# A change to a kernel

A Trainium2 kernel in Tile for eight cores. Each change is traced through the code before it is run; then its result is given, and at the end why.

## The inputs

From the reference program:

~~~python
kernel_name = 'mk_vit_tower_d1_tok_img512_r4_0fbce1'
~~~

The reference program's inputs, by name, type and shape, before any split over the cores:

~~~text
x: bfloat16 [16, 128, 60, 108]
L0_tok_W: bfloat16 [128, 6272]
L0_tok_b: bfloat16 [128]
L0_attn_qkv_w: bfloat16 [384, 128]
L0_attn_qkv_b: bfloat16 [384]
L0_attn_out_w: bfloat16 [128, 128]
L0_attn_out_b: bfloat16 [128]
L0_ffn_ln1_g: bfloat16 [128]
L0_ffn_ln1_b: bfloat16 [128]
L0_ffn_Wq: bfloat16 [128, 128]
L0_ffn_bq: bfloat16 [128]
L0_ffn_Wk: bfloat16 [128, 128]
L0_ffn_bk: bfloat16 [128]
L0_ffn_Wv: bfloat16 [128, 128]
L0_ffn_bv: bfloat16 [128]
L0_ffn_Wo: bfloat16 [128, 128]
L0_ffn_bo: bfloat16 [128]
L0_ffn_gate_W: bfloat16 [128, 8]
L0_ffn_gate_b: bfloat16 [8]
L0_ffn_W1: bfloat16 [8, 128, 512]
L0_ffn_b1: bfloat16 [8, 512]
L0_ffn_W2: bfloat16 [8, 512, 128]
L0_ffn_b2: bfloat16 [8, 128]
~~~

## The kernel

This version passes the check below. Parts that the changes do not touch are left out, as marked.

~~~python
import numpy as np
import concourse.bass as bass
import concourse.tile as tile
from concourse import mybir
from concourse.masks import make_identity
F32 = mybir.dt.float32
BF16 = mybir.dt.bfloat16
F16 = mybir.dt.float16
ALU = mybir.AluOpType
ACTF = mybir.ActivationFunctionType
AX = mybir.AxisListType
T = 720
H = 8
NCH = 6
SAFE = 4800.0
CH = [128, 128, 128, 128, 128, 80]
GQ = [(0, 256), (256, 256), (512, 208)]
def input_shard_spec():
    return {"x": (("core_a", "core_b", "hbm"), None, None, None)}
def _rope_tables():
    inv = (1.0 / 10000.0 ** (np.arange(0, 16, 2, dtype=np.float32) / np.float32(16))).astype(np.float32)
    pos = np.zeros(T, np.float32)
    for c in range(4):
        pos[c * 128:(c + 1) * 128] = (c // 2) * 256 + np.arange(128) * 2 + c % 2
    pos[512:] = np.arange(512, 720)
    ang = pos[None, :] * inv[:, None]
    return np.tile(np.cos(ang), (16, 1)).astype(np.float32), np.tile(np.sin(ang), (16, 1)).astype(np.float32)
class Kern:
    def __init__(self, tc, ins, outs):
        self.tc, self.nc, self.ins, self.outs = tc, tc.nc, ins, outs
    def setup(self):
        nc, ins, cp = self.nc, self.ins, self.const
        self.idf = cp.tile([128, 128], F32, name="idf")
        make_identity(nc, self.idf[:])
        self.idb = cp.tile([128, 128], BF16, name="idb")
        self.idh = cp.tile([128, 128], F16, name="idh")
        nc.vector.tensor_copy(self.idb[:], self.idf[:])
        nc.vector.tensor_copy(self.idh[:], self.idf[:])
        self.neghalf = cp.tile([128, NCH], F32, name="neghalf")
        nc.vector.memset(self.neghalf[:], -0.5)
        self.ones0 = cp.tile([128, 128], BF16, name="ones0")
        nc.vector.memset(self.ones0[:], 0.0)
        nc.vector.memset(self.ones0[0:1, :], 1.0)
        self.x_sb = [self.big.tile([128, 60, 108], BF16, name=f"x{b}", tag=f"x{b}") for b in range(2)]
        self.wraw = self.big.tile([128, 6272], BF16, name="wraw", tag="bigA0")
        W, x = ins["L0_tok_W"], ins["x"]
        for lo, hi in ((0, 2096), (2096, 4192), (4192, 6272)):
            nc.sync.dma_start(out=self.wraw[:, lo:hi], in_=W[:, lo:hi])
        for lo, hi in ((0, 32), (32, 60)):
            nc.sync.dma_start(out=self.x_sb[0][:, lo:hi, :], in_=x[0, :, lo:hi, :])
        self.nq = cp.tile([128, 4, 8], F32, name="nq")
        self.nk = cp.tile([128, 4, 8], F32, name="nk")
        nc.gpsimd.memset(self.nq[:], 0.0)
        nc.gpsimd.memset(self.nk[:], 0.0)
        self.okint = cp.tile([1, 1], mybir.dt.int32, name="okint")
        self.hmb = cp.tile([128, 8], BF16, name="hmb")
        rows = cp.tile([40, 128], BF16, name="rows")
# ... lines 58 to 60 left out
        self.qkvw = qkvw = cp.tile([128, 4, 128], BF16, name="qkvw")
        q.dma_start(out=qkvw[:, 0:3, :], in_=ins["L0_attn_qkv_w"][:, :].rearrange("(a p) c -> p a c", p=128))
        q.dma_start(out=qkvw[:, 3, :], in_=ins["L0_attn_out_w"][:, :])
        q.dma_start(out=rows[32:33, :], in_=ins["L0_tok_b"][:].unsqueeze(0))
        q.dma_start(out=rows[33:35, :], in_=ins["L0_attn_qkv_b"][0:256].rearrange("(a p) -> a p", p=128))
        q.dma_start(out=rows[35:36, :], in_=ins["L0_ffn_bq"][:].unsqueeze(0))
        q.dma_start(out=rows[36:37, :], in_=ins["L0_ffn_ln1_g"][:].unsqueeze(0))
        q.dma_start(out=rows[37:38, :], in_=ins["L0_ffn_ln1_b"][:].unsqueeze(0))
        q.dma_start(out=rows[0:32, :], in_=ins["L0_ffn_b1"][:, :].rearrange("e (j p) -> (e j) p", p=128))
        cosd, sind = _rope_tables()
        hmd = np.kron(np.eye(8), np.ones((16, 1)))
        self.tab = cp.tile([128, 2 * T + 16], F32, name="tab")
        nc.sync.dma_start(out=self.tab[:], in_=nc.inline_tensor(np.concatenate([cosd, sind, hmd, np.tile(np.arange(8, 0, -1), (128, 1))], 1).astype(np.float32), name="rope_tab")[:, :])
        self.cos, self.sin, self.hm = self.tab[:, 0:T], self.tab[:, T:2 * T], self.tab[:, 2 * T:2 * T + 8]
        self.w8 = self.tab[:, 2 * T + 8:2 * T + 16]
        for lo, hi in ((0, 32), (32, 60)):
            nc.sync.dma_start(out=self.x_sb[1][:, lo:hi, :], in_=x[1, :, lo:hi, :])
        brow = cp.tile([128, 5, 128], BF16, name="brow")
        nc.vector.memset(brow[:], 0.0)
        q.dma_start(out=brow[0:1, 0, :], in_=ins["L0_attn_qkv_b"][256:384].unsqueeze(0))
        q.dma_start(out=brow[0:1, 1, :], in_=ins["L0_attn_out_b"][:].unsqueeze(0))
        q.dma_start(out=brow[0:1, 2, :], in_=ins["L0_ffn_bv"][:].unsqueeze(0))
        q.dma_start(out=brow[0:1, 3, :], in_=ins["L0_ffn_bo"][:].unsqueeze(0))
        q.dma_start(out=brow[0:1, 4, 0:8], in_=ins["L0_ffn_gate_b"][:].unsqueeze(0))
        self.brow = brow
        w2 = cp.tile([128, 4, 128], BF16, name="w2nd")
        for i, n in enumerate(("Wq", "Wk", "Wv", "Wo")):
            nc.sync.dma_start(out=w2[:, i, :], in_=ins["L0_ffn_" + n][:, :])
        self.w2 = w2
        self.gateW = cp.tile([128, 8], BF16, name="gateW")
        nc.sync.dma_start(out=self.gateW[:], in_=ins["L0_ffn_gate_W"][:, :])
        self.b2p = cp.tile([128, 128], BF16, name="b2p")
        nc.vector.memset(self.b2p[:], 0.0)
        nc.sync.dma_start(out=self.b2p[0:8, :], in_=ins["L0_ffn_b2"][:, :])
        self.W1 = cp.tile([128, 8, 512], BF16, name="W1")
        self.W2 = cp.tile([128, 8, 4, 128], BF16, name="W2")
        nc.sync.dma_start(out=self.W1[:], in_=ins["L0_ffn_W1"][:, :, :].rearrange("e p f -> p e f"))
        nc.sync.dma_start(out=self.W2[:], in_=ins["L0_ffn_W2"][:, :, :].rearrange("e (j p) d -> p e j d", p=128))
        self.wT = self.big.tile([128, 49, 128], BF16, name="wTok")
        self.vA = [[cp.tile([128, NCH, H, 17], F16, name=f"vA{b}{l}") for l in range(2)] for b in range(2)]
        self.mpad = [cp.tile([128, NCH, 128], F16, name=f"mpad{b}") for b in range(2)]
        self.mv = [[cp.tile([128, NCH, 2], F32, name=f"mv{b}{l}") for l in range(3)] for b in range(2)]
        for b in range(2):
            for l in range(2):
                nc.gpsimd.memset(self.vA[b][l][:], 1.0)
            nc.gpsimd.memset(self.mpad[b][:], 0.0)
            for l in range(3):
                nc.gpsimd.memset(self.mv[b][l][:], 1.0)
    def setup2(self):
        nc, ins, cp, rows, qkvw = self.nc, self.ins, self.const, self.rows, self.qkvw
        ps = self.ms([128, 40], BF16)
        nc.tensor.transpose(ps[:, :], rows[:, :], self.idb[0:40, 0:40])
        self.cols = cp.tile([128, 40], F32, name="cols")
        nc.vector.tensor_copy(self.cols[:], ps[:])
        nc.vector.tensor_copy(self.hmb[:], self.hm)
        ps = self.ms([128, 4, 128], BF16)
        for i in range(4):
            nc.tensor.transpose(ps[:, i, :], qkvw[:, i, :], self.idb[:])
        wT = cp.tile([128, 6, 128], BF16, name="wT1")
        nc.vector.tensor_scalar(wT[:, 0, :], ps[:, 0, :], 0.25, None, ALU.mult)
        nc.vector.tensor_copy(wT[:, 1:4, :], ps[:, 1:4, :])
        rI = cp.tile([128, 128], BF16, name="rI")
        def rot(dst, src):
            d = dst.rearrange("p (g r f) -> p g r f", r=2, f=4)
            s = src.rearrange("p (g r f) -> p g r f", r=2, f=4)
            nc.vector.tensor_scalar(d[:, :, 0, :], s[:, :, 1, :], -1.0, None, ALU.mult)
            nc.vector.tensor_copy(d[:, :, 1, :], s[:, :, 0, :])
# ... lines 128 to 131 left out
        qb = cp.tile([128, 2], BF16, name="qb16")
        nc.vector.tensor_scalar(qb[:, 0:1], self.cols[:, 33:34], 0.25, None, ALU.mult)
        nc.vector.tensor_copy(qb[:, 1:2], self.cols[:, 34:35])
        ps = self.ms([128, 2], F32)
        nc.tensor.matmul(ps[:, :], lhsT=rI[:, :], rhs=qb[:, :], start=True, stop=True)
        self.qkb = cp.tile([128, 4], F32, name="qkb")
        nc.vector.tensor_copy(self.qkb[:, 0:2], qb[:, :])
        nc.vector.tensor_copy(self.qkb[:, 2:4], ps[:, :])
    def ms(self, shape, dt):
        if self.boot:
            return self.pss.tile(shape, dt, name="msb", tag="sc")
        return self.psm.tile(shape, dt, name="ms", tag="ms")
    def tick(self, budget):
        live = 0
        for ent in list(self.hi):
            if ent[1] is None and live >= 3:
                continue
            if ent[1]:
                ent[1] -= 1
            else:
                try:
                    ent[1] = next(ent[0])
                except StopIteration:
                    self.hi.remove(ent)
                    continue
            live += ent[1] is not None
        self.credit = min(self.credit + budget, budget)
        while self.credit > 0 and self.lo:
            try:
                self.credit -= next(self.lo[0])
            except StopIteration:
                self.lo.pop(0)
    def need(self, key, budget=0.8):
        while key not in self.done:
            assert self.hi or self.lo, key
            self.tick(budget)
    def copy(self, out, in_, l):
        if l == 0:
            self.nc.scalar.copy(out, in_)
        else:
            self.nc.vector.tensor_copy(out, in_)
    def tok_w(self, g):
        nc = self.nc
        v = self.wraw[:].rearrange("p (c k) -> p k c", k=49)
        ps = self.ms([128, 7, 128], BF16)
        for i in range(7):
            nc.tensor.transpose(ps[:, i, :], v[:, g * 7 + i, :], self.idb[:])
        eng = nc.scalar.copy if g % 2 == 0 else nc.vector.tensor_copy
        eng(self.wT[:, g * 7:(g + 1) * 7, :], ps[:])
    def conv(self, b):
        nc = self.nc
        h0T = self.one.tile([128, T], F32, name="h0T", tag=f"h0T{b}")
        self.h0T[b] = h0T
        gs = [3, 0, 1, 2, 4, 5, 6]
        order = [24] + [g * 7 + i for g in gs for i in range(7) if g * 7 + i != 24]
        for hf in range(2):
            if b == 0 and hf == 1:
                ps = self.psa.tile([128, 10, 36], F32, name="cv0", tag="av")
            else:
                ps = self.psc.tile([128, 10, 36], F32, name="cv", tag="cv")
            for i, kk in enumerate(order):
                if b == 0 and hf == 0 and i % 7 == 0:
                    if i == 0:
                        self.tok_w(gs[0])
                    if i < 42:
                        self.tok_w(gs[i // 7 + 1])
                    else:
                        self.setup2()
                kh, kw = divmod(kk, 7)
                lo = max(10 * hf, 1 if kh < 3 else 0)
                hi = min(10 * hf + 9, (62 - kh) // 3)
                wl = 1 if kw < 3 else 0
                wh = min(35, (110 - kw) // 3)
                nh, nw = hi - lo + 1, wh - wl + 1
                r0, c0 = 3 * lo + kh - 3, 3 * wl + kw - 3
                rhs = self.x_sb[b][:, r0:r0 + 3 * (nh - 1) + 1:3, c0:c0 + 3 * (nw - 1) + 1:3]
                nc.tensor.matmul(ps[:, lo - 10 * hf:hi + 1 - 10 * hf, wl:wh + 1], lhsT=self.wT[:, kk, :], rhs=rhs,
                                 start=(i == 0), stop=(i == 48))
                if i < 48:
                    yield 0.153
            flat = ps[:].rearrange("p a b -> p (a b)")
            def evac(dst, lo, hi, two):
                i = flat[:, lo:hi]
                if two:
                    i = i.rearrange("p (t c) -> p t c", c=2)
                if True:
                    nc.scalar.activation(dst, i, ACTF.Identity, bias=self.cols[:, 32:33])
                else:
                    nc.vector.tensor_scalar(dst, i, self.cols[:, 32:33], None, ALU.add)
            g1 = h0T[:, 256:512].rearrange("p (c t) -> p t c", c=2)
            if hf == 0:
                evac(h0T[:, 0:256].rearrange("p (c t) -> p t c", c=2), 0, 256, True)
                self.done.add(("h0T", b, 0))
                evac(g1[:, 0:52, :], 256, 360, True)
            else:
                evac(g1[:, 52:128, :], 0, 152, True)
                evac(h0T[:, 512:720], 152, 360, False)
                self.done.update({("h0T", b, 1), ("h0T", b, 2)})
            yield 0.153 if b == 0 else 2.0
    def front0(self, b, g):
        nc = self.nc
        while ("h0T", b, g) not in self.done:
            yield None
        yield 1
        ps = self.ms([128, 2, 128], F32)
        for i in range(2):
            c = 2 * g + i
            nc.tensor.transpose(ps[0:CH[c], i, :], self.h0T[b][:, c * 128:c * 128 + CH[c]], self.idf[:])
        h0 = self.h0[b]
        if g < 2:
            self.copy(h0[:, 2 * g:2 * g + 2, :], ps[:], 0)
        else:
            self.copy(h0[:, 4, :], ps[:, 0, :], 0)
            self.copy(h0[0:80, 5, :], ps[0:80, 1, :], 0)
        yield from self.front(b, 0, g, h0)
    def front(self, b, l, g, src):
        nc = self.nc
        mv = self.mv[b][l]
        cs = [2 * g, 2 * g + 1]
        q0, nq = GQ[g]
        sl = slice(q0, q0 + nq)
        st = self.work.tile([128, 2, 6], F32, name="bnst", tag="bnst")
        for i, c in enumerate(cs):
            nc.vector.bn_stats(st[0:CH[c], i, :], src[0:CH[c], c, :])
            nc.vector.bn_aggr(mv[0:CH[c], c, :], st[0:CH[c], i, :])
        ve = self.work.tile([128, 2], F32, name="ve", tag="ve")
        nc.vector.tensor_scalar(ve[:], mv[:, 2 * g:2 * g + 2, 1], 1e-5, None, ALU.add)
        rs = self.work.tile([128, 2], F32, name="rs", tag="rs")
        nc.gpsimd.tensor_tensor(out=rs[:], in0=ve[:], in1=self.neghalf[:, 0:2], op=ALU.pow)
        if l == 1:
            a = self.x2[b]
            aa = [a[:, c, :] for c in cs]
        else:
            a = self.work.tile([128, 2, 128], F16, name="a", tag="a", bufs=3)
            aa = [a[:, i, :] for i in range(2)]
        for i, c in enumerate(cs):
            n = CH[c]
            nc.vector.tensor_scalar(aa[i][0:n, :], src[0:n, c, :], mv[0:n, c, 0:1], rs[0:n, i:i + 1], ALU.subtract, ALU.mult)
        yield 3
        ps = self.ms([128, 256], F16)
        for i, c in enumerate(cs):
            n = CH[c]
            nc.tensor.transpose(ps[:, i * 128:i * 128 + n], aa[i][0:n, :], self.idh[0:n, 0:n])
        if l == 2:
            aT = self.tT[b]
            nc.vector.tensor_scalar(aT[:, sl], ps[:, 0:nq], self.cols[:, 36:37], self.cols[:, 37:38], ALU.mult, ALU.add)
            self.done.add(("front", b, l, g))
            return
        aT = self.work.tile([128, 256], F16, name="aT", tag="aT", bufs=3)
        self.copy(aT[:, 0:nq], ps[:, 0:nq], l)
        yield 0
        if l == 0:
            sq, sk = yield from self.qk1(b, g, aT, sl, nq)
        else:
            sq, sk = yield from self.qk2(b, g, aT, sl, nq)
        w, bi = (self.wT1[:, 2, :], 0) if l == 0 else (self.w2[:, 2, :], 2)
        vA = self.vA[b][l]
        ps = self.ms([128, 2, 128], F32)
        for i, c in enumerate(cs):
            n = CH[c]
            nc.tensor.matmul(ps[0:n, i, :], lhsT=aT[:, i * 128:i * 128 + n], rhs=w, start=(i == 0), stop=False, skip_group_check=True)
            nc.tensor.matmul(ps[0:n, i, :], lhsT=self.ones0[:, 0:n], rhs=self.brow[:, bi, :], start=False, stop=True, skip_group_check=True)
        pv = ps[:].rearrange("p c (h d) -> p c h d", h=H)
        if g < 2:
            self.copy(vA[:, 2 * g:2 * g + 2, :, 0:16], pv, l)
        else:
            self.copy(vA[:, 4, :, 0:16], pv[:, 0], l)
            self.copy(vA[0:80, 5, :, 0:16], pv[0:80, 1], l)
        yield 1
        self.done.add(("front", b, l, g))
        if not self.fb:
            yield 3
            self.norms(b, l, g, sq, sk)
    def masks(self, b, l, k, sl, nq):
        kM = self.kM[b][l]
        for h in range(H):
            m = self.hm[:, h:h + 1]
            if b + l == 0 and h < 3:
                self.nc.scalar.activation(kM[:, h, sl], k[:, 0:nq], ACTF.Copy, scale=m)
            elif h < 5:
                self.nc.vector.tensor_scalar(kM[:, h, sl], k[:, 0:nq], m, None, ALU.mult)
            else:
                self.nc.gpsimd.tensor_scalar(kM[:, h, sl], k[:, 0:nq], m, 1.0, ALU.mult, ALU.mult)
    def square(self, x, nm):
        if self.fb:
            return None
        t = self.work.tile([128, 256], BF16, name=nm, tag=nm, bufs=3)
        self.nc.gpsimd.tensor_tensor(out=t[:, 0:x.shape[-1]], in0=x, in1=x, op=ALU.mult)
        return t
    def norms(self, b, l, g, sq, sk):
        nc = self.nc
        ps = self.ms([128, 2, 2, 8], F32)
        for i in range(2):
            n = CH[2 * g + i]
            for j, t in enumerate((sq, sk)):
                nc.tensor.matmul(ps[0:n, i, j, :], lhsT=t[:, i * 128:i * 128 + n], rhs=self.hmb[:], start=(i + j == 0), stop=True, skip_group_check=True)
        for i in range(2):
            n = CH[2 * g + i]
            for j, t in enumerate((self.nq, self.nk)):
                o = t[0:n, 2 * b + l, :]
                nc.vector.tensor_tensor(out=o, in0=o, in1=ps[0:n, i, j, :], op=ALU.max)
        self.done.add(("norm", b, l, g))
    def bound(self):
        nc, work = self.nc, self.work
        while any(("norm", b, l, g) not in self.done for b in range(2) for l in range(2) for g in range(3)):
            yield None
        yield 1
        ps = self.ms([32, 2, 128], F32)
        for j, t in enumerate((self.nq, self.nk)):
            nc.tensor.transpose(ps[:, j, :], t[:].rearrange("p a h -> p (a h)"), self.idf[:])
        r = work.tile([32, 2], F32, name="br", tag="br", bufs=1)
        nc.vector.tensor_reduce(r[:], ps[:], axis=AX.X, op=ALU.max)
        ok = work.tile([32, 1], F32, name="bk", tag="bk", bufs=1)
        nc.vector.tensor_tensor(out=ok[:], in0=r[:, 0:1], in1=r[:, 1:2], op=ALU.mult)
        nc.vector.tensor_scalar(ok[:], ok[:], SAFE, None, ALU.is_le)
        yield 2
        ps = self.ms([1, 32], F32)
        nc.tensor.transpose(ps[:, :], ok[:, :], self.idf[0:32, 0:32])
        f = work.tile([1, 1], F32, name="bf", tag="bf", bufs=1)
        nc.vector.tensor_reduce(f[:], ps[:], axis=AX.X, op=ALU.min)
        nc.vector.tensor_copy(self.okint[:], f[:])
        self.done.add("bound")
    def qk1(self, b, g, aT, sl, nq):
        nc = self.nc
        for qk in (1, 0):
# ... lines 357 to 359 left out
            u = self.work.tile([128, 256], F32, name="ru", tag="ru")
            w = self.work.tile([128, 256], F32, name="rw", tag="rw")
# ... lines 362 to 366 left out
            else:
                k = self.work.tile([128, 256], F16, name="k", tag="k")
                nc.vector.tensor_tensor(out=k[:, 0:nq], in0=u[:, 0:nq], in1=w[:, 0:nq], op=ALU.add)
                self.masks(b, 0, k, sl, nq)
                sk = self.square(k[:, 0:nq], "sk")
            yield 0
        return sq, sk
    def qk2(self, b, g, aT, sl, nq):
        nc = self.nc
        p = self.ms([128, 2, 256], F32)
        nc.tensor.matmul(p[:, 0, 0:nq], lhsT=self.w2[:, 1, :], rhs=aT[:, 0:nq], start=True, stop=True, skip_group_check=True)
        nc.tensor.matmul(p[:, 1, 0:nq], lhsT=self.w2[:, 0, :], rhs=aT[:, 0:nq], start=False, stop=True, skip_group_check=True)
        k = self.work.tile([128, 256], F16, name="k", tag="k")
        nc.vector.tensor_copy(k[:, 0:nq], p[:, 0, 0:nq])
        self.masks(b, 1, k, sl, nq)
        sk = self.square(k[:, 0:nq], "sk")
        nc.vector.tensor_scalar(self.q[b][1][:, sl], p[:, 1, 0:nq], self.cols[:, 35:36], 0.25, ALU.add, ALU.mult)
        sq = self.square(self.q[b][1][:, sl], "sq")
        yield 0
        return sq, sk
    def attn(self, b, l):
        nc = self.nc
        q, kM, vA = self.q[b][l], self.kM[b][l], self.vA[b][l]
        for g, (q0, nq) in enumerate(GQ):
            self.need(("front", b, l, g))
            self.boot = False
            av = [None]
            for kc in range(NCH):
                self.need(("front", b, l, kc // 2))
                n = CH[kc]
                for hg in range(2):
                    sc = self.pss.tile([128, 2, 512], F32, name="sc", tag="sc")
                    for i in range(4):
                        nc.tensor.matmul(sc[0:n, i // 2, (i % 2) * nq:(i % 2) * nq + nq], lhsT=kM[:, hg * 4 + i, kc * 128:kc * 128 + n],
                                         rhs=q[:, q0:q0 + nq], start=(i % 2 == 0), stop=True, skip_group_check=True)
                    E = self.epool.tile([128, 2, 512], BF16, name="E", tag="E")
                    nc.scalar.activation(E[0:n, :, 0:2 * nq], sc[0:n, :, 0:2 * nq], ACTF.Exp)
                    self.pend.append((kc + hg == 0, lambda E=E, kc=kc, hg=hg, g=g, nq=nq, av=av: self.av(b, l, g, nq, kc, hg, E, vA, av)))
                    for _ in range(2):
                        if len(self.pend) > (4 if self.pend[0][0] else 2):
                            self.pend.pop(0)[1]()
                    self.tick(self.budget)
    def av(self, b, l, g, nq, kc, hg, E, vA, avl):
        nc = self.nc
        if avl[0] is None:
            avl[0] = self.psa.tile([128, 2, H, 17], F32, name="av", tag="av")
# ... lines 413 to 423 left out
        R = self.work.tile([128, 2, H], F32, name="R", tag="R")
        at = self.work.tile([128, 2, 128], F16, name="at", tag="at", bufs=3)
        groups = [(128, slice(0, 2))] if nq == 256 else [(128, slice(0, 1)), (80, slice(1, 2))]
        ac = self.work.tile([128, 2, H, 17], F32, name="ac", tag="ac")
# ... lines 428 to 435 left out
    def safe_attn(self, b, l):
        nc = self.nc
        q, kM, vA = self.q[b][l], self.kM[b][l], self.vA[b][l]
        for g, (q0, nq) in enumerate(GQ):
            at = self.work.tile([128, 2, 128], F16, name="at", tag="at", bufs=3)
            for qc in range(2):
                n = min(128, nq - 128 * qc)
                o = q0 + 128 * qc
                av = self.psa.tile([128, H, 17], F32, name="av", tag="av")
                for h in range(H):
                    sc = self.pss.tile([128, 2, 512], F32, name="sc", tag="sc")
                    for hf in range(2):
                        nc.tensor.matmul(sc[0:n, hf, 0:360], lhsT=q[:, o:o + n], rhs=kM[:, h, hf * 360:hf * 360 + 360], start=True, stop=True)
                    mx = self.work.tile([128, 1], F32, name="smx", tag="smx")
                    nc.vector.tensor_reduce(mx[0:n], sc[0:n, :, 0:360], axis=AX.XY, op=ALU.max)
                    nc.vector.tensor_scalar(mx[0:n], mx[0:n], -1.0, None, ALU.mult)
                    E = self.epool.tile([128, 2, 512], BF16, name="E", tag="E")
# ... lines 453 to 457 left out
                    P = self.epool.tile([128, NCH, 128], BF16, name="P", tag="E")
                    nc.vector.tensor_copy(P[:, 0:5, 0:n], pt[:, 0:5, 0:n])
                    nc.vector.tensor_copy(P[0:80, 5, 0:n], pt[0:80, 5, 0:n])
                    for c in range(NCH):
                        nc.tensor.matmul(av[0:n, h, :], lhsT=P[0:CH[c], c, 0:n], rhs=vA[0:CH[c], c, h, :], start=(h == 0 and c == 0), stop=(c == NCH - 1), skip_group_check=True)
                R = self.work.tile([128, H], F32, name="sR", tag="sR")
                nc.vector.reciprocal(R[0:n], av[0:n, :, 16])
                nc.vector.tensor_tensor(out=at[0:n, qc, :].rearrange("p (h d) -> p h d", h=H), in0=av[0:n, :, 0:16],
                                        in1=R[0:n, :].unsqueeze(2).to_broadcast([n, H, 16]), op=ALU.mult)
            groups = [(128, slice(0, 2))] if nq == 256 else [(128, slice(0, 1)), (80, slice(1, 2))]
            self.hi.append([self.post(b, l, g, nq, at, groups), 0])
            while self.hi:
                self.tick(0)
    def fallback(self, mine):
        self.fb = True
        self.done = {k for k in self.done if not (k[0] == "front" and k[2] > 0 or k[0] == "gate")}
        for l in range(2):
            for b in range(2):
                self.safe_attn(b, l)
        for b in range(2):
            self.hi.append([self.gate(b), None])
            while self.hi:
                self.tick(0)
        self.moe(0, mine[0])
        while self.pend:
            self.pend.pop(0)[1]()
    def post(self, b, l, g, nq, at, groups):
        nc = self.nc
        nqc = [128, nq - 128]
        wo, bi, res, dst = (self.wT1[:, 3, :], 1, self.h0[b], self.h1[b]) if l == 0 else (self.w2[:, 3, :], 3, self.x2[b], self.y[b])
        pt = self.ms([128, 256], F16)
        for qc in range(2):
            nc.tensor.transpose(pt[:, qc * 128:qc * 128 + nqc[qc]], at[0:nqc[qc], qc, :], self.idh[0:nqc[qc], 0:nqc[qc]])
        aT = self.work.tile([128, 256], F16, name="atT", tag="atT", bufs=3)
        nc.vector.tensor_copy(aT[:, 0:nq], pt[:, 0:nq])
        yield 0
        po = self.ms([128, 2, 128], F32)
        for qc in range(2):
            n = nqc[qc]
            nc.tensor.matmul(po[0:n, qc, :], lhsT=aT[:, qc * 128:qc * 128 + n], rhs=wo, start=(qc == 0), stop=False, skip_group_check=True)
            nc.tensor.matmul(po[0:n, qc, :], lhsT=self.ones0[:, 0:n], rhs=self.brow[:, bi, :], start=False, stop=True, skip_group_check=True)
        for n, s in groups:
            d = slice(2 * g + s.start, 2 * g + s.stop)
            nc.vector.tensor_tensor(out=dst[0:n, d, :], in0=po[0:n, s, :], in1=res[0:n, d, :], op=ALU.add)
        yield from self.front(b, l + 1, g, dst)
    def gate(self, b):
        nc, tT, h1 = self.nc, self.tT[b], self.h1[b]
        while any(("front", b, 2, g) not in self.done for g in range(3)):
            yield None
        yield 1
        lg = self.ms([128, NCH, 8], F32)
        for c in range(NCH):
            n = CH[c]
            nc.tensor.matmul(lg[0:n, c, :], lhsT=tT[:, c * 128:c * 128 + n], rhs=self.gateW[:], start=(c == 0), stop=False, skip_group_check=True)
            nc.tensor.matmul(lg[0:n, c, :], lhsT=self.ones0[:, 0:n], rhs=self.brow[:, 4, 0:8], start=False, stop=True, skip_group_check=True)
        ls = self.work.tile([128, NCH, 8], F32, name="ls", tag="ls")
        nc.vector.memset(ls[:], 0.0)
        nc.vector.tensor_copy(ls[:, 0:5, :], lg[:, 0:5, :])
        nc.vector.tensor_copy(ls[0:80, 5, :], lg[0:80, 5, :])
        mx = self.work.tile([128, NCH], F32, name="mx", tag="mx")
        nc.vector.tensor_reduce(mx[:], ls[:], axis=AX.X, op=ALU.max)
        d = self.work.tile([128, NCH, 8], F32, name="gd", tag="gd")
        nc.vector.tensor_tensor(out=d[:], in0=ls[:], in1=mx[:].unsqueeze(2).to_broadcast([128, NCH, 8]), op=ALU.subtract)
        ex = self.work.tile([128, NCH, 8], F32, name="ex", tag="ex")
        nc.scalar.activation(ex[:], d[:], ACTF.Tanh, scale=0.5)
        dn = self.work.tile([128, NCH, 8], F32, name="dn", tag="dn")
# ... lines 524 to 526 left out
        gs = self.work.tile([128, NCH], F32, name="gs", tag="gs")
        nc.vector.tensor_reduce(gs[:], ex[:], axis=AX.X, op=ALU.add)
        gw = self.work.tile([128, NCH], F32, name="gw", tag="gw")
        nc.vector.reciprocal(gw[:], gs[:])
        oh = self.work.tile([128, NCH, 8], F32, name="oh", tag="oh")
        nc.vector.tensor_scalar(oh[:], d[:], 0.0, None, ALU.is_ge)
        w8 = self.w8.unsqueeze(1).to_broadcast([128, NCH, 8])
        nc.vector.tensor_tensor(out=oh[:], in0=oh[:], in1=w8, op=ALU.mult)
        me = self.work.tile([128, NCH], F32, name="me", tag="me")
        nc.vector.tensor_reduce(me[:], oh[:], axis=AX.X, op=ALU.max)
        nc.vector.tensor_tensor(out=oh[:], in0=oh[:], in1=me[:].unsqueeze(2).to_broadcast([128, NCH, 8]), op=ALU.is_equal)
        m, acc = self.gt[b]
        nc.vector.tensor_tensor(out=m[:], in0=oh[:], in1=gw[:].unsqueeze(2).to_broadcast([128, NCH, 8]), op=ALU.mult)
        mp = self.mpad[b]
        nc.vector.tensor_copy(mp[:, :, 0:8], m[:])
        yield 4
        pt = self.ms([128, T], F16)
# ... lines 544 to 546 left out
        mT = self.work.tile([128, T], F16, name="mT", tag="mT")
        nc.vector.tensor_copy(mT[:], pt[:])
        yield 1
        for g in range(2):
# ... lines 551 to 557 left out
            if g == 0:
                nc.vector.tensor_tensor(out=acc[:, 0:4, :], in0=ps[:], in1=h1[:, 0:4, :], op=ALU.add)
            else:
                nc.vector.tensor_tensor(out=acc[:, 4, :], in0=ps[:, 0, :], in1=h1[:, 4, :], op=ALU.add)
                nc.vector.tensor_tensor(out=acc[0:80, 5, :], in0=ps[0:80, 1, :], in1=h1[0:80, 5, :], op=ALU.add)
        self.done.add(("gate", b))
    def moe(self, b, mine):
        nc, tT = self.nc, self.tT[b]
        po = [None]
        self.need(("gate", b))
        m, acc = self.gt[b]
        def second(e, j, hid):
            if j == 0:
                big = self.psa.tile([128, 4, 128], F32, name="pob", tag="av") if e % 2 == 0 else self.psc.tile([128, 4, 128], F32, name="pod", tag="cv")
                po[0] = [big, self.ms([128, 2, 128], F32)]
            p = po[0]
            for c in range(NCH):
                n = CH[c]
                nc.tensor.matmul(p[c // 4][0:n, c % 4, :], lhsT=hid[:, c * 128:c * 128 + n], rhs=self.W2[:, e, j, :],
                                 start=(j == 0 and c % 4 == 0), stop=(j == 3), skip_group_check=True)
            if j == 3:
                for c in range(NCH):
                    n = CH[c]
                    o = mine[0:n, c, :] if e == 7 else acc[0:n, c, :]
                    nc.vector.scalar_tensor_tensor(o, p[c // 4][0:n, c % 4, :], m[0:n, c, e:e + 1], acc[0:n, c, :], ALU.mult, ALU.add)
        for e in range(8):
            for j in range(4):
                sc = self.pss.tile([128, 2, 512], F32, name="sc", tag="sc")
                for hf in range(2):
                    nc.tensor.matmul(sc[:, hf, 0:360], lhsT=self.W1[:, e, j * 128:(j + 1) * 128], rhs=tT[:, hf * 360:hf * 360 + 360], start=True, stop=True)
                hid = self.epool.tile([128, T], BF16, name="hid", tag="hid", bufs=4)
                nc.scalar.activation(hid[:].rearrange("p (a b) -> p a b", a=2), sc[:, :, 0:360], ACTF.Gelu_apprx_tanh,
                                     bias=self.cols[:, e * 4 + j:e * 4 + j + 1])
                self.pend.append((False, lambda e=e, j=j, hid=hid: second(e, j, hid)))
                if len(self.pend) > 1:
                    self.pend.pop(0)[1]()
                self.tick(0)
    def gather(self, b, mine):
        nc, tc = self.nc, self.tc
        every = self.big.tile([128, 8, NCH * 128], BF16, name="every", tag=["bigA1", "x1"][b])
        with tc.collective(replica_groups=[list(range(8))], shared_outs=[every[:]], sems=1) as cc:
            (recv,) = cc.sems
            cc.remote_dma_broadcast_einops(every[:], mine[:].rearrange("p c d -> p (c d)"), remote_sem=recv, repeat="R p f -> S p R f")
            cc.wait_inc(recv, 16, acquire=[every[:]])
        out = self.outs[0].rearrange("(r b) t d -> b r t d", b=2)[b]
        for g in range(2):
            nc.sync.dma_start(out=out[:, g * 256:g * 256 + 256, :].rearrange("r (p c) d -> p r (c d)", c=2), in_=every[:, :, g * 256:g * 256 + 256])
        nc.scalar.dma_start(out=out[:, 512:640, :].rearrange("r p d -> p r d"), in_=every[:, :, 512:640])
        nc.scalar.dma_start(out=out[:, 640:720, :].rearrange("r p d -> p r d"), in_=every[0:80, :, 640:768])
    def run(self):
        tc, nc = self.tc, self.nc
        self.hi, self.lo, self.done, self.pend = [], [], set(), []
        self.budget, self.boot, self.maxsteps, self.credit = 0.45, True, 6, 0.0
        self.h0T, self.fb = [None, None], False
        with (
            tc.tile_pool(name="const", bufs=1) as self.const,
            tc.tile_pool(name="big", bufs=1) as self.big,
            tc.tile_pool(name="one", bufs=1) as self.one,
            tc.tile_pool(name="work", bufs=2) as self.work,
            tc.tile_pool(name="epool", bufs=7) as self.epool,
            tc.tile_pool(name="pss", bufs=2, space=bass.MemoryType.PSUM) as self.pss,
            tc.tile_pool(name="psa", bufs=1, space=bass.MemoryType.PSUM) as self.psa,
            tc.tile_pool(name="psc", bufs=1, space=bass.MemoryType.PSUM) as self.psc,
            tc.tile_pool(name="psm", bufs=2, space=bass.MemoryType.PSUM) as self.psm,
        ):
            def both(shape, dt, nm):
                return [self.one.tile(shape, dt, name=f"{nm}{b}", tag=f"{nm}{b}") for b in range(2)]
            self.h0 = both([128, NCH, 128], F32, "h0")
            self.h1 = both([128, NCH, 128], F32, "h1")
            self.y = both([128, NCH, 128], F32, "y")
            self.x2 = both([128, NCH, 128], F16, "x2")
            self.gt = list(zip(both([128, NCH, 8], F32, "m"), self.y))
            self.tT = both([128, T], F16, "tT")
            qs = [both([128, T], F16, f"q{l}") for l in range(2)]
            k1 = both([128, H, T], F16, "kM")
            self.q = [[qs[l][b] for l in range(2)] for b in range(2)]
            with tc.manual_schedule(engines={mybir.EngineType.PE}):
                self.setup()
                self.kM = [[k1[b], self.big.tile([128, H, T], F16, name=f"kM2{b}", tag=["bigA0", "x0"][b])] for b in range(2)]
                for b in range(2):
                    self.lo.append(self.conv(b))
                    for g in range(3):
                        self.hi.append([self.front0(b, g), None])
                for l in range(2):
                    for b in range(2):
                        if l == 1:
                            self.hi.append([self.gate(b), None])
                        if b + l == 2:
                            self.hi.append([self.bound(), None])
                        self.attn(b, l)
                mine = both([128, NCH, 128], BF16, "mine")
                for b in range(2):
                    nc.gpsimd.memset(mine[b][:, 5, :], 0.0)
                while self.pend:
                    self.pend.pop(0)[1]()
                    self.tick(0)
                self.moe(0, mine[0])
                while self.pend:
                    self.pend.pop(0)[1]()
                self.need(("gate", 1))
                self.need("bound")
                ok = nc.values_load(self.okint[0:1, 0:1], min_val=0, max_val=1)
                with tc.If(ok < 1):
                    self.fallback(mine)
                self.gather(0, mine[0])
                self.moe(1, mine[1])
                while self.pend:
                    self.pend.pop(0)[1]()
                self.gather(1, mine[1])
def kernel(tc, ins, outs):
    Kern(tc, ins, outs).run()
~~~

## The check

Each version is built for the chip and then run in the instruction-level simulator with its race detector on. The run must end, and the outputs must be finite and agree with the reference within bounds. A version can fail by a data race, a semaphore race, a deadlock, NaN or inf, wrong values, a read of memory that it has not written, or a refusal by the build. The simulator fills memory that was never written with NaN and refuses most reads of bytes that still belong to an earlier tile. Tile gives a tile its slot at its first write; tiles of one tag take their slots in the order in which the code first writes them, while other ready work may be reordered; a deadlock over slots is found when the kernel is built.

## Change 1, to the kernel above

~~~diff
--- before.py
+++ after.py
@@ -15,6 +15,7 @@
 SAFE = 4800.0
 CH = [128, 128, 128, 128, 128, 80]
 GQ = [(0, 256), (256, 256), (512, 208)]
+WAIT = None
 def input_shard_spec():
     return {"x": (("core_a", "core_b", "hbm"), None, None, None)}
 def _rope_tables():
@@ -68,6 +69,8 @@
         q.dma_start(out=rows[37:38, :], in_=ins["L0_ffn_ln1_b"][:].unsqueeze(0))
         q.dma_start(out=rows[0:32, :], in_=ins["L0_ffn_b1"][:, :].rearrange("e (j p) -> (e j) p", p=128))
         cosd, sind = _rope_tables()
+        sel = np.zeros((128, 8, 128), np.float16)
+        sel[np.arange(8), np.arange(8), :] = 1.0
         hmd = np.kron(np.eye(8), np.ones((16, 1)))
         self.tab = cp.tile([128, 2 * T + 16], F32, name="tab")
         nc.sync.dma_start(out=self.tab[:], in_=nc.inline_tensor(np.concatenate([cosd, sind, hmd, np.tile(np.arange(8, 0, -1), (128, 1))], 1).astype(np.float32), name="rope_tab")[:, :])
@@ -93,9 +96,15 @@
         nc.vector.memset(self.b2p[:], 0.0)
         nc.sync.dma_start(out=self.b2p[0:8, :], in_=ins["L0_ffn_b2"][:, :])
         self.W1 = cp.tile([128, 8, 512], BF16, name="W1")
-        self.W2 = cp.tile([128, 8, 4, 128], BF16, name="W2")
+        self.W2 = cp.tile([128, 4, 8, 128], BF16, name="W2")
+        self.sel = cp.tile([128, 8, 128], F16, name="sel")
+        nc.sync.dma_start(out=self.sel[:], in_=nc.inline_tensor(sel, name="expert_sel")[:, :, :])
+        self.b1p = cp.tile([128, 512], BF16, name="b1p")
+        nc.gpsimd.memset(self.b1p[:], 0.0)
+        nc.sync.dma_start(out=self.b1p[0:8, :], in_=ins["L0_ffn_b1"][:, :])
         nc.sync.dma_start(out=self.W1[:], in_=ins["L0_ffn_W1"][:, :, :].rearrange("e p f -> p e f"))
-        nc.sync.dma_start(out=self.W2[:], in_=ins["L0_ffn_W2"][:, :, :].rearrange("e (j p) d -> p e j d", p=128))
+        for j in range(4):
+            nc.sync.dma_start(out=self.W2[:, j], in_=ins["L0_ffn_W2"][:, j * 128:(j + 1) * 128, :].rearrange("e p d -> p e d"))
         self.wT = self.big.tile([128, 49, 128], BF16, name="wTok")
         self.vA = [[cp.tile([128, NCH, H, 17], F16, name=f"vA{b}{l}") for l in range(2)] for b in range(2)]
         self.mpad = [cp.tile([128, NCH, 128], F16, name=f"mpad{b}") for b in range(2)]
@@ -156,11 +165,16 @@
                     continue
             live += ent[1] is not None
         self.credit = min(self.credit + budget, budget)
-        while self.credit > 0 and self.lo:
+        skip = 0
+        while self.credit > 0 and skip < min(len(self.lo), 2):
             try:
-                self.credit -= next(self.lo[0])
+                r = next(self.lo[skip])
+                if r is WAIT:
+                    skip += 1
+                else:
+                    self.credit -= r
             except StopIteration:
-                self.lo.pop(0)
+                self.lo.pop(skip)
     def need(self, key, budget=0.8):
         while key not in self.done:
             assert self.hi or self.lo, key
@@ -303,6 +317,8 @@
             yield 3
             self.norms(b, l, g, sq, sk)
     def masks(self, b, l, k, sl, nq):
+        if self.kM[b][l] is None:
+            self.kM[b][l] = self.big.tile([128, H, T], F16, name=f"kM{b}{l}", tag=f"x{l}")
         kM = self.kM[b][l]
         for h in range(H):
             m = self.hm[:, h:h + 1]
@@ -386,9 +402,10 @@
         return sq, sk
     def attn(self, b, l):
         nc = self.nc
-        q, kM, vA = self.q[b][l], self.kM[b][l], self.vA[b][l]
+        q, vA = self.q[b][l], self.vA[b][l]
         for g, (q0, nq) in enumerate(GQ):
             self.need(("front", b, l, g))
+            kM = self.kM[b][l]
             self.boot = False
             av = [None]
             for kc in range(NCH):
@@ -478,7 +495,8 @@
             self.hi.append([self.gate(b), None])
             while self.hi:
                 self.tick(0)
-        self.moe(0, mine[0])
+        for b in range(2):
+            self.moe(b, mine[b])
         while self.pend:
             self.pend.pop(0)[1]()
     def post(self, b, l, g, nq, at, groups):
@@ -500,6 +518,117 @@
             d = slice(2 * g + s.start, 2 * g + s.stop)
             nc.vector.tensor_tensor(out=dst[0:n, d, :], in0=po[0:n, s, :], in1=res[0:n, d, :], op=ALU.add)
         yield from self.front(b, l + 1, g, dst)
+    def mo(self, shape, dt):
+        if self.tail:
+            self.tail += 1
+            if self.tail % 3:
+                return self.pss.tile(shape, dt, name="mot", tag="sc")
+        return self.psc.tile(shape, dt, name="mo", tag="cv")
+    def experts(self, b, g):
+        nc = self.nc
+        q0, nq = GQ[g]
+        sl = slice(q0, q0 + nq)
+        cs = [2 * g, 2 * g + 1]
+        tT, acc = self.tT[b], self.y[b]
+        work = self.work
+        while ("front", b, 2, g) not in self.done:
+            yield WAIT
+        yield WAIT
+        lg = self.mo([128, 2, 8], F32)
+        for i, c in enumerate(cs):
+            n = CH[c]
+            nc.tensor.matmul(lg[0:n, i, :], lhsT=tT[:, c * 128:c * 128 + n], rhs=self.gateW[:], start=(i == 0), stop=False, skip_group_check=True)
+            nc.tensor.matmul(lg[0:n, i, :], lhsT=self.ones0[:, 0:n], rhs=self.brow[:, 4, 0:8], start=False, stop=True, skip_group_check=True)
+        ls = work.tile([128, 2, 8], F32, name="ls", tag="ls")
+        if g < 2:
+            nc.vector.tensor_copy(ls[:], lg[:])
+        else:
+            nc.vector.memset(ls[:], 0.0)
+            nc.vector.tensor_copy(ls[:, 0, :], lg[:, 0, :])
+            nc.vector.tensor_copy(ls[0:80, 1, :], lg[0:80, 1, :])
+        def bc(v):
+            return v.unsqueeze(2).to_broadcast([128, 2, 8])
+        mx = work.tile([128, 2], F32, name="mx", tag="mx")
+        nc.vector.tensor_reduce(mx[:], ls[:], axis=AX.X, op=ALU.max)
+        d = work.tile([128, 2, 8], F32, name="gd", tag="gd")
+        nc.vector.tensor_tensor(out=d[:], in0=ls[:], in1=bc(mx[:]), op=ALU.subtract)
+        ex = work.tile([128, 2, 8], F32, name="ex", tag="ex")
+        nc.scalar.activation(ex[:], d[:], ACTF.Exp)
+        eq = work.tile([128, 2, 8], F32, name="eq", tag="eq")
+        nc.vector.tensor_scalar(eq[:], d[:], 0.0, None, ALU.is_ge)
+        nc.vector.tensor_tensor(out=eq[:], in0=eq[:], in1=self.w8.unsqueeze(1).to_broadcast([128, 2, 8]), op=ALU.mult)
+        me = work.tile([128, 2], F32, name="me", tag="me")
+        nc.vector.tensor_reduce(me[:], eq[:], axis=AX.X, op=ALU.max)
+        oh = work.tile([128, 2, 8], F32, name="oh", tag="oh")
+        nc.vector.tensor_tensor(out=oh[:], in0=eq[:], in1=bc(me[:]), op=ALU.is_equal)
+        mp = self.mpad[b][:, 2 * g:2 * g + 2, :]
+        nc.vector.tensor_copy(mp[:, :, 0:8], oh[:])
+        gs = work.tile([128, 2], F32, name="gs", tag="gs")
+        nc.vector.tensor_reduce(gs[:], ex[:], axis=AX.X, op=ALU.add)
+        gw = work.tile([128, 2], F32, name="gw", tag="gw")
+        nc.vector.reciprocal(gw[:], gs[:])
+        m = work.tile([128, 2, 8], F32, name="m", tag="m", bufs=3)
+        nc.vector.scalar_tensor_tensor(m[:], oh[:], 0.5, bc(gw[:]), ALU.mult, ALU.mult)
+        yield WAIT
+        yield WAIT
+        yield WAIT
+        pt = self.mo([128, 256], F16)
+        for i, c in enumerate(cs):
+            n = CH[c]
+            nc.tensor.transpose(pt[:, i * 128:i * 128 + n], mp[0:n, i, :], self.idh[0:n, 0:n])
+        ohT = work.tile([128, 256], F16, name="ohT", tag="ohT", bufs=3)
+        nc.vector.tensor_copy(ohT[:, 0:nq], pt[:, 0:nq])
+        yield WAIT
+        tM = work.tile([128, 8, 256], F16, name="tM", tag="tM")
+        for e in range(0, 8, 2):
+            yield WAIT
+            ps = self.mo([128, 2, 256], F32)
+            for i in range(2):
+                nc.tensor.matmul(ps[:, i, 0:nq], lhsT=self.sel[:, e + i, :], rhs=ohT[:, 0:nq], start=(i == 0), stop=True, skip_group_check=True)
+            nc.vector.tensor_tensor(out=tM[:, e:e + 2, 0:nq], in0=ps[:, :, 0:nq], in1=tT[:, sl].unsqueeze(1).to_broadcast([128, 2, nq]), op=ALU.mult)
+        yield WAIT
+        ps = self.mo([128, 2, 128], F32)
+        for i, c in enumerate(cs):
+            n = CH[c]
+            nc.tensor.matmul(ps[0:n, i, :], lhsT=ohT[:, i * 128:i * 128 + n], rhs=self.b2p[:], start=(i == 0), stop=True, skip_group_check=True)
+        for i, c in enumerate(cs):
+            n = CH[c]
+            nc.vector.scalar_tensor_tensor(acc[0:n, c, :], ps[0:n, i, :], gw[0:n, i:i + 1], self.h1[b][0:n, c, :], ALU.mult, ALU.add)
+        yield WAIT
+        hid = work.tile([128, 4, 256], BF16, name="hid", tag="hid")
+        for jp in range(2):
+            ps = self.mo([128, 2, 256], F32)
+            for jj in range(2):
+                j = 2 * jp + jj
+                for e in range(9):
+                    w, r = (self.W1[:, e, j * 128:(j + 1) * 128], tM[:, e, 0:nq]) if e < 8 else (self.b1p[:, j * 128:(j + 1) * 128], ohT[:, 0:nq])
+                    nc.tensor.matmul(ps[:, jj, 0:nq], lhsT=w, rhs=r, start=(jj == 0 and e == 0), stop=(e == 8), skip_group_check=True)
+                    yield 0.13
+            self.gelu(hid[:, 2 * jp:2 * jp + 2, 0:nq], ps[:, :, 0:nq], nq)
+            yield WAIT
+        yield WAIT
+        for i, c in enumerate(cs):
+            n = CH[c]
+            for hf in range(2):
+                ps = self.mo([128, 4, 128], F32)
+                for j in range(4):
+                    nc.tensor.matmul(ps[0:n].rearrange("p e d -> p (e d)"), lhsT=hid[:, j, i * 128:i * 128 + n],
+                                     rhs=self.W2[:, j, 4 * hf:4 * hf + 4, :].rearrange("p e d -> p (e d)"), start=(j == 0), stop=(j == 3))
+                    yield 0.25
+                for e in range(4):
+                    o = self.mine[b][0:n, c, :] if hf == 1 and e == 3 else acc[0:n, c, :]
+                    nc.vector.scalar_tensor_tensor(o, ps[0:n, e, :], m[0:n, i, 4 * hf + e:4 * hf + e + 1], acc[0:n, c, :], ALU.mult, ALU.add)
+                yield WAIT
+        self.done.add(("moe", b, g))
+    def gelu(self, out, ps, nq):
+        nc = self.nc
+        c = 0.044715
+        x, sq, th = (self.work.tile([128, 2, 256], F32, name=n, tag=n, bufs=1)[:, :, 0:nq] for n in ("gx", "gq", "gt"))
+        nc.vector.tensor_copy(x, ps)
+        nc.gpsimd.tensor_tensor(out=sq, in0=x, in1=x, op=ALU.mult)
+        nc.vector.scalar_tensor_tensor(sq, sq, 1.0 / c, x, ALU.add, ALU.mult)
+        nc.scalar.activation(th, sq, ACTF.Tanh, scale=float(np.sqrt(2.0 / np.pi) * c))
+        nc.vector.scalar_tensor_tensor(out, th, 1.0, x, ALU.add, ALU.mult)
     def gate(self, b):
         nc, tT, h1 = self.nc, self.tT[b], self.h1[b]
         while any(("front", b, 2, g) not in self.done for g in range(3)):
@@ -573,7 +702,7 @@
             p = po[0]
             for c in range(NCH):
                 n = CH[c]
-                nc.tensor.matmul(p[c // 4][0:n, c % 4, :], lhsT=hid[:, c * 128:c * 128 + n], rhs=self.W2[:, e, j, :],
+                nc.tensor.matmul(p[c // 4][0:n, c % 4, :], lhsT=hid[:, c * 128:c * 128 + n], rhs=self.W2[:, j, e, :],
                                  start=(j == 0 and c % 4 == 0), stop=(j == 3), skip_group_check=True)
             if j == 3:
                 for c in range(NCH):
@@ -592,29 +721,34 @@
                 if len(self.pend) > 1:
                     self.pend.pop(0)[1]()
                 self.tick(0)
-    def gather(self, b, mine):
+    def gather(self, b, groups, tag):
         nc, tc = self.nc, self.tc
-        every = self.big.tile([128, 8, NCH * 128], BF16, name="every", tag=["bigA1", "x1"][b])
+        c0, c1 = 2 * groups[0], 2 * groups[-1] + 2
+        every = self.big.tile([128, 8, (c1 - c0) * 128], BF16, name="every", tag=tag)
         with tc.collective(replica_groups=[list(range(8))], shared_outs=[every[:]], sems=1) as cc:
             (recv,) = cc.sems
-            cc.remote_dma_broadcast_einops(every[:], mine[:].rearrange("p c d -> p (c d)"), remote_sem=recv, repeat="R p f -> S p R f")
+            cc.remote_dma_broadcast_einops(every[:], self.mine[b][:, c0:c1, :].rearrange("p c d -> p (c d)"), remote_sem=recv, repeat="R p f -> S p R f")
             cc.wait_inc(recv, 16, acquire=[every[:]])
         out = self.outs[0].rearrange("(r b) t d -> b r t d", b=2)[b]
-        for g in range(2):
-            nc.sync.dma_start(out=out[:, g * 256:g * 256 + 256, :].rearrange("r (p c) d -> p r (c d)", c=2), in_=every[:, :, g * 256:g * 256 + 256])
-        nc.scalar.dma_start(out=out[:, 512:640, :].rearrange("r p d -> p r d"), in_=every[:, :, 512:640])
-        nc.scalar.dma_start(out=out[:, 640:720, :].rearrange("r p d -> p r d"), in_=every[0:80, :, 640:768])
+        for g in groups:
+            o = (2 * g - c0) * 128
+            eng = nc.sync if g % 2 == 0 else nc.scalar
+            if g < 2:
+                eng.dma_start(out=out[:, g * 256:g * 256 + 256, :].rearrange("r (p c) d -> p r (c d)", c=2), in_=every[:, :, o:o + 256])
+            else:
+                nc.sync.dma_start(out=out[:, 512:640, :].rearrange("r p d -> p r d"), in_=every[:, :, o:o + 128])
+                nc.scalar.dma_start(out=out[:, 640:720, :].rearrange("r p d -> p r d"), in_=every[0:80, :, o + 128:o + 256])
     def run(self):
         tc, nc = self.tc, self.nc
         self.hi, self.lo, self.done, self.pend = [], [], set(), []
-        self.budget, self.boot, self.maxsteps, self.credit = 0.45, True, 6, 0.0
-        self.h0T, self.fb = [None, None], False
+        self.budget, self.boot, self.maxsteps, self.credit = 0.3, True, 6, 0.0
+        self.h0T, self.fb, self.tail = [None, None], False, 0
         with (
             tc.tile_pool(name="const", bufs=1) as self.const,
             tc.tile_pool(name="big", bufs=1) as self.big,
             tc.tile_pool(name="one", bufs=1) as self.one,
             tc.tile_pool(name="work", bufs=2) as self.work,
-            tc.tile_pool(name="epool", bufs=7) as self.epool,
+            tc.tile_pool(name="epool", bufs=6) as self.epool,
             tc.tile_pool(name="pss", bufs=2, space=bass.MemoryType.PSUM) as self.pss,
             tc.tile_pool(name="psa", bufs=1, space=bass.MemoryType.PSUM) as self.psa,
             tc.tile_pool(name="psc", bufs=1, space=bass.MemoryType.PSUM) as self.psc,
@@ -629,40 +763,46 @@
             self.gt = list(zip(both([128, NCH, 8], F32, "m"), self.y))
             self.tT = both([128, T], F16, "tT")
             qs = [both([128, T], F16, f"q{l}") for l in range(2)]
-            k1 = both([128, H, T], F16, "kM")
             self.q = [[qs[l][b] for l in range(2)] for b in range(2)]
             with tc.manual_schedule(engines={mybir.EngineType.PE}):
                 self.setup()
-                self.kM = [[k1[b], self.big.tile([128, H, T], F16, name=f"kM2{b}", tag=["bigA0", "x0"][b])] for b in range(2)]
+                def kmask(b, l, pool, tag):
+                    return pool.tile([128, H, T], F16, name=f"kM{b}{l}", tag=tag)
+                self.mine = both([128, NCH, 128], BF16, "mine")
+                for b in range(2):
+                    nc.gpsimd.memset(self.mine[b][:, 5, :], 0.0)
+                self.kM = [[kmask(0, 0, self.one, "kM"), kmask(0, 1, self.big, "bigA0")], [None, None]]
                 for b in range(2):
                     self.lo.append(self.conv(b))
                     for g in range(3):
                         self.hi.append([self.front0(b, g), None])
-                for l in range(2):
-                    for b in range(2):
-                        if l == 1:
-                            self.hi.append([self.gate(b), None])
-                        if b + l == 2:
-                            self.hi.append([self.bound(), None])
-                        self.attn(b, l)
-                mine = both([128, NCH, 128], BF16, "mine")
-                for b in range(2):
-                    nc.gpsimd.memset(mine[b][:, 5, :], 0.0)
+                self.attn(0, 0)
+                self.lo += [self.experts(0, g) for g in range(3)]
+                self.attn(0, 1)
+                self.attn(1, 0)
+                self.hi.append([self.bound(), None])
+                self.lo += [self.experts(1, g) for g in range(3)]
+                self.attn(1, 1)
                 while self.pend:
                     self.pend.pop(0)[1]()
-                    self.tick(0)
-                self.moe(0, mine[0])
-                while self.pend:
-                    self.pend.pop(0)[1]()
-                self.need(("gate", 1))
+                    self.tick(0.5)
+                self.tail = 1
+                for g in range(3):
+                    self.need(("front", 1, 2, g))
                 self.need("bound")
                 ok = nc.values_load(self.okint[0:1, 0:1], min_val=0, max_val=1)
                 with tc.If(ok < 1):
-                    self.fallback(mine)
-                self.gather(0, mine[0])
-                self.moe(1, mine[1])
-                while self.pend:
-                    self.pend.pop(0)[1]()
-                self.gather(1, mine[1])
+                    lo, self.lo, done = self.lo, [], self.done
+                    self.fallback(self.mine)
+                    self.lo, self.done, self.fb = lo, done, False
+                while ("moe", 0, 2) not in self.done:
+                    self.tick(1.0)
+                self.gather(0, (0, 1, 2), "x0")
+                while ("moe", 1, 1) not in self.done:
+                    self.tick(1.0)
+                self.gather(1, (0, 1), "bigA0")
+                while self.lo:
+                    self.tick(1.0)
+                self.gather(1, (2,), "x1")
 def kernel(tc, ins, outs):
     Kern(tc, ins, outs).run()
~~~

### Trace

1. The hunks in order.
   - `WAIT = None`: a yield marker.
   - `sel`: one-hot f16 constant [128,8,128].
   - setup: `W2` becomes [p,j,e,d]; new `sel`, `b1p`; four W2 DMAs.
   - `tick`: two background generators; `WAIT` skips to the second.
   - `masks` and `attn`: kM of b=1 made lazily in tags x0, x1.
   - `fallback`: both images.
   - `mo`, `experts`, `gelu`: PSUM tag cv, or sc in the tail; new work tags.
   - `moe`: W2 index order.
   - `gather`: a range of groups and a tag.
   - `run`: budget 0.3, epool 6, `mine` early, `experts` replaces `gate` and `moe`, the If moved, three gathers.

2. Space. Removed: one kM (11520 bytes), bigA1 (12288), one E slot (2048). Added: sel 2048, b1p 1024, tM 2×8192/2=8192, ohT 1536, hid 4096, gx/gq/gt 6144, small tiles (`eq`, `m`) 320. The sum does not grow. PSUM tags are unchanged: sc 4 banks, av 1, cv 1, ms 2; every `mo` shape fits one bank.

3. Who writes the constants first? `b1p` is memset, then rows 0:8 get a DMA; `sel` gets its whole tile; the four W2 loads cover j=0..3. `W2[:, j, e, :]` in `moe` agrees with the new layout. Every new name has a writer.

4. Expert arithmetic. `sel[:, e, :]` has ones on row e only, so the matmul copies row e of `ohT` to all partitions; `tM` is the token masked by its expert. The sum over nine terms adds the selected W1 product and the bias through `b1p`. `gelu` forms (x²+1/c)·x, times √(2/π)·c inside Tanh, then (1+th)·x; the missing half is the `0.5` in `m`. `gw` is 1/Σexp(d), the winning probability. `acc` starts with b2·gw + h1. Values agree.

5. Partial chunk, g=2: `ls` is memset, then rows 0:80 of chunk 5 are copied; `ohT` and `tM` are written over 208 columns and read over 208. `mine[:,5,:]` is memset before the 80-row write. No unwritten byte is read.

6. PSUM flags. `lg`, the b2 product and the `sel` product set start on i=0 only, whose M is 128; the Trainium skill's PSUM page says this clears the whole bank on the quadrants written, so the second columns overwrite. In hid, start is at jj=0,e=0, and jj=1 finds clear bits. The W2 block is 4·128=512 fp32, exactly a bank. This closes.

7. Engines. The only new GpSimd arithmetic is `sq = x*x`, both in SBUF after `nc.vector.tensor_copy(x, ps)`. Vector operations take one PSUM tensor each. Legal.

8. Slot reuse. x0: x image 0, then kM10, first written by front(1,0,·), which needs h0T of b=1 and so all of conv(0); then gather 0. x1: image 1, kM11, the last gather. bigA0: wraw, kM01, gather (1,(0,1)). `fallback` reads the kM tiles before any gather. Orders agree.

9. Can two experts collide on cv, which has one slot? `mo` outside the tail takes cv, and a generator stopped at `yield 0.13` still holds it. The first generator is at WAIT when the second runs, so danger needs the second one inside hid while the first still has `mo` calls. Reaching hid takes 11 WAITs, entered at the 12th next(). The first gives 7 WAITs from its hid to its end.

10. Count for e01 behind e00. Fronts of one image are about 12 attention ticks apart; e00 spends 11 on its prelude, so e01 starts near zero and has 7 steps when e00 ends. As leader it gives 4 more prelude WAITs plus 7, so e02 gets 11, one short of hid. The same 7 and 11 follow for b=1.

11. Could conv(1) delay e00 until both fronts are ready, which would put them in lockstep? conv(1) costs about 96·0.153+4=18.7. The boot `need` ticks at 0.8 give it roughly 7, attn(0,0) some 11 more, so it ends early in attn(0,1), before front(0,2,0). The margin is an estimate, but it closes the suspicion on the likely count.

12. What is open across `tc.If`? A tick normally ends when credit runs out, that is at a 0.13 or 0.25 yield, with `ps` held. `fallback` then runs `moe`, whose odd e takes `pod` in cv. If the held tile is in cv, its remaining matmuls stand after the If, and `pod` inside the If would wait for them: a cycle at build, even if the branch is never taken.

13. Which tag is held? `self.tail = 1` precedes the `need` calls, which run about six ticks at 0.8, several `mo` calls. `tail % 3` then gives sc, cv, sc in turn, so a held tile is in cv about one time in three. If it is in sc, one of two sc slots is left, and `moe` needs one at a time; `safe_attn` is partly left out (453–457) and its `pt` tag is unseen. The exact phase depends on the yields of `qk1` and on the `av` closure.

14. Other tags across the If: `gw` has two slots. The group just fronted has hardly started, so one slot is free for `gate`. `m`, `ohT`, `tM` and work `hid` are not used by the fallback. Fallback results followed by resumed experts would be mixed, but only if `ok < 1` holds at run time.

15. After the If, `self.lo, self.done, self.fb = lo, done, False` restores the generators. `while ("moe", 0, 2)` and the later loops make progress each tick, and each gather follows the writes of its `mine` columns in code.

16. Forecast: no certain fault follows. The strongest risk is a slot deadlock, from cv held across the If or from two experts meeting in cv. The riskiest access is `pod` in the fallback; `if self.tail % 3: return self.pss.tile(...)` is what usually keeps the held tile off cv. A pass is somewhat more likely than a deadlock.

Verdict before the run: it passes the check (chance of passing: 60 in 100).

### Result

The version deadlocked.

~~~text
concourse.bass_interp.DeadlockException: Deadlock detected!
Tile every_10345 (needed by I-10347, InstRemoteDMABroadcastHostgenTriggerAnt from kernel.py::728) is waiting for a slot of tag 'x0' of pool 'big' (bufs=1); all of that tag's slots are held by kM10_888.
Tile gw_9407 (needed by I-4211, BassTileConditionalBlock from kernel.py::794) is waiting for a slot of tag 'gw' (without tag= or offset=, a tile's tag is its name) of pool 'work' (bufs=2); only 1 of that tag's slots is held (by gw_4115), but this control-flow block can't start until as many are free as its body uses.
If the tiles on a line above must be live at the same time, raise bufs= for their tag or give some of them another tag.
Core 0, ins I-10329, InstMatmult from kernel.py::615 deadlocked waiting for instruction I-10288, InstMatmult from kernel.py::705 to start in instruction I-10329
Core 0, ins I-10329, InstMatmult from kernel.py::615 deadlocked waiting for instruction I-4211, BassTileConditionalBlock from kernel.py::794 to start in instruction I-10329
Core 0, ins I-10330, InstMatmult from kernel.py::615 deadlocked waiting for instruction I-10329, InstMatmult from kernel.py::615 to start in instruction I-10330
Core 0, ins I-10330, InstMatmult from kernel.py::615 deadlocked waiting for instruction I-10288, InstMatmult from kernel.py::705 to start in instruction I-10330
Core 0, ins I-10331, InstMatmult from kernel.py::615 deadlocked waiting for instruction I-10330, InstMatmult from kernel.py::615 to start in instruction I-10331
Core 0, ins I-10333, InstTensorScalarPtr from kernel.py::620 deadlocked waiting for instruction I-9864, InstTensorScalarPtr from kernel.py::711 to complete in instruction I-10333
Core 0, ins I-10333, InstTensorScalarPtr from kernel.py::620 deadlocked
~~~

## Trying a fix

Step 14 asked for one free gw slot. The message sets another rule: gw_9407 belongs to a `gate` inside the If, whose body runs `gate` for both images, so both gw slots must be free; gw_4115 holds one. Its last reader, the b2 product's scaling in a suspended `experts`, is traced after the If. I-10329, a W2 matmul traced before gather 0, shows group (0,2) unfinished too, so gw_4115 is likely (1,0)'s. PE order puts these matmuls behind I-4211: a cycle. every_10345 merely follows, since `fallback` reads kM10. The last line is cut. The change's If with open generators set it off. This repair leaves no started group open there; renaming gw would still let old masks overwrite fallback results. Unstarted (1,2) may wait and overlap the gathers.

~~~diff
--- before.py
+++ after.py
@@ -791,4 +791,8 @@
                     self.need(("front", 1, 2, g))
                 self.need("bound")
+                last = self.lo.pop()
+                while self.lo:
+                    for _ in self.lo.pop(0):
+                        pass
                 ok = nc.values_load(self.okint[0:1, 0:1], min_val=0, max_val=1)
                 with tc.If(ok < 1):
@@ -796,4 +800,5 @@
                     self.fallback(self.mine)
                     self.lo, self.done, self.fb = lo, done, False
+                self.lo.append(last)
                 while ("moe", 0, 2) not in self.done:
                     self.tick(1.0)
~~~

Every started group ends before the If, so gw and the PSUM tags are free for its body, and kM10 is released after it. Running the groups one after another also keeps two of them from meeting in cv. Group (1,2), third or later in the list, is unstarted and reads final `tT` and `h1` in either branch. No space is added. The remaining risk is a collective or value fault after the If that the deadlock hid; a pass is likelier. Chance of passing: 77 in 100.

The patched version passed the check.

The pass confirms that the If builds once no started group is left open, and that the gathers behind it build too; the patched version was not run on a chip. The patch cures the fault, but it orders more than the fault needs. Group (0,2) was still unfinished at the If, and `tick` advances only the first two entries of `self.lo`, so (1,1) had not started and could have waited as (1,2) does. It gives up part of an overlap: (0,2) had to end before gather 0 in the change too, but (1,0) and (1,1) now also end before it, and only (1,2) is left to overlap gathers. The two `while ("moe", ...)` loops no longer do anything. Nothing shows that the run took the fallback branch, so its results are not proven.

## Why change 1 failed

The rule comes from the message: a control-flow block "can't start until as many are free as its body uses". Two `gate` calls in the body use both slots of a tag with bufs=2, so one slot held from outside is enough to block it.

The tile lives long in `experts`: nine WAITs lie between `nc.vector.reciprocal(gw[:], gs[:])` and the b2 line that reads `gw[0:n, i:i + 1]`.

In the earlier kernel, `self.need(("gate", b))` in `moe(0, mine[0])` and then `self.need(("gate", 1))` finished both gates before the If.

On a chip. The build stops while the instructions are being ordered, so no program exists and nothing reaches a chip.

The trace in hindsight. Step 14 went wrong. It reached the right tag and place, then closed with "one slot is free for `gate`". That assumed the block needs one slot at a time. Counting the body's tiles per tag would have shown two against one free slot.

"The group just fronted has hardly started" looked at the wrong group. It holds for (1,2), which had not started, but the printed ids indicate that image 0's last group was unfinished, so its successor (1,0) could be well into its prelude and hold a gw slot. Step 16's "no certain fault follows" falls with this. Step 13's "`moe` needs one at a time" is the same mistake: `moe` makes many `sc` tiles, so the body uses both `sc` slots, and a tile held in `sc` would block the If just as one in `cv` would. So `self.tail % 3`, which step 16 relied on, gives no protection.

The WAIT counts in steps 9 and 10 (11 and 7) recount correctly. Steps 12 and 13 named a second fault: a PSUM tile held across the If. The message names no PSUM tag, so the run does not show that fault, and the patched version cannot have it, because it ends the started groups first.

Step 14's last sentence saw that fallback results and resumed experts would be mixed. The patched version removes that too: the fallback recomputes after the ended groups, and group (1,2) starts after it.

To carry over. When generators may be suspended across a `tc.If`, count for each tag shared with the body all tiles the body uses (at most `bufs`, since further ones reuse the body's own slots), add the others first written before the If whose last use is issued after it, and compare with `bufs`.
